# A change to a kernel

A Trainium2 kernel in raw Bass. Each change is traced through the code before it is run; then its result is given, and at the end why.

## The inputs

The reference program's inputs, by name, type and shape:

~~~text
L0_attn_a_hidden_states: float32 [2, 512, 256]
L0_attn_a_x_proj_w: float32 [48, 256]
L0_attn_a_dt_proj_w: float32 [256, 16]
L0_attn_a_dt_proj_b: float32 [256]
L0_attn_a_A_log: float32 [256, 16]
L0_attn_a_D: float32 [256]
L0_attn_b_gamma: float32 [256]
L0_attn_b_Wq: float32 [256, 2048]
L0_attn_b_Wkv: float32 [256, 256]
L0_attn_b_Wo: float32 [2048, 256]
L0_ffn_gate_w: float32 [16, 256]
L0_ffn_Wg: float32 [16, 256, 128]
L0_ffn_Wu: float32 [16, 256, 128]
L0_ffn_Wd: float32 [16, 128, 256]
L0_ffn_sWg: float32 [256, 256]
L0_ffn_sWu: float32 [256, 256]
L0_ffn_sWd: float32 [256, 256]
L1_attn_a_Wq: float32 [2048, 256]
L1_attn_a_Wk: float32 [512, 256]
L1_attn_a_Wv: float32 [512, 256]
L1_attn_a_Wo: float32 [256, 2048]
L1_attn_b_wq: float32 [256, 2048]
L1_attn_b_wk: float32 [256, 2048]
L1_attn_b_wv: float32 [256, 2048]
L1_attn_b_wo: float32 [2048, 256]
L1_ffn_gate_w: float32 [64, 256]
L1_ffn_w_gate: float32 [64, 256, 176]
L1_ffn_w_up: float32 [64, 256, 176]
L1_ffn_w_down: float32 [64, 176, 256]
L1_ffn_sw_gate: float32 [256, 352]
L1_ffn_sw_up: float32 [256, 352]
L1_ffn_sw_down: float32 [352, 256]
~~~

## The kernel

This version passes the check below. Parts that the changes do not touch are left out, as marked.

~~~python
import math
import concourse.bass as bass
from concourse import mybir
F32 = mybir.dt.float32
BF16 = mybir.dt.bfloat16
F32R = mybir.dt.float32r
ALU = mybir.AluOpType
ACT = mybir.ActivationFunctionType
AX = mybir.AxisListType
P = 128
T, H = 1024, 256
SEQ = 512
NSEQ = T // SEQ
NT, NC = T // P, H // P
# ... lines 15 to 19 left out
NU0 = NE0 + 2
# ... lines 21 to 28 left out
class Count:
    def __init__(self, nc, name, prime=0, sem=None):
        self.sem = nc.alloc_semaphore(f"{name}_{nc.next_id()}") if sem is None else sem
        self.prime = prime
class Area:
    def __init__(self, nc, low, high):
        self.nc, self.low, self.high = nc, low, high
    def take(self, name, shape, dtype, top=False):
        size = math.prod(shape[1:]) * (2 if dtype == BF16 else 4)
        size = -(-size // 32) * 32
        assert self.low + size <= self.high, (name, size, self.low, self.high)
        if top:
            self.high -= size
            at = self.high
        else:
            at = self.low
            self.low += size
        return self.nc.alloc_sbuf_tensor_at(f"{name}_{self.nc.next_id()}", shape, dtype, offset=at)
class Stage:
    def __init__(self, nc, g, nr, older):
        self.nc, self.g, self.nr, self.counts, self.bodies = nc, g, nr, [], {}
        self.next = None
        for c in older.counts if older else ():
            nc.release_semaphore(c.sem)
# ... lines 53 to 55 left out
    def areas(self):
        z3, z2, z1, z4 = (Area(self.nc, low, high) for low, high in self.g.zones)
# ... lines 58 to 84 left out
def wait(eng, count, n, i=0, per=0):
    if isinstance(i, int):
        n += i * per
        if n > 0:
            eng.wait_ge(count.sem, n + count.prime)
    else:
        assert n + count.prime > 0, (count.sem, n)
        eng.wait_ge(count.sem, i * per + (n + count.prime))
# ... lines 93 to 102 stand in the diff
        return range(s * NT // 2, (s + 1) * NT // 2)
    def wait_xt(self, eng, s):
        wait(eng, self.kept[s], NC)
    def wait_parts(self, eng, s):
        wait(eng, self.c["low"], NC * (s + 1))
    def wait_xn(self, eng):
        wait(eng, self.c["normed"], NT)
    def stats(self, dve, s):
        g, c = self.g, self.c
        for t in self.tiles(s):
            if self.after and t % 2 == 0:
                wait(dve, *self.after(t))
# ... lines 115 to 118 left out
    def root(self, act, s):
        g, c, cut = self.g, self.c, slice(s * NT // 2, (s + 1) * NT // 2)
        wait(act, c["moments"], (s + 1) * NT // 2)
        if self.again:
            op = act.activation(g.std[:, cut], g.mv[:, cut, 1], ACT.Sqrt, scale=1.0 + EPS, bias=g.eps2[:, 0:1])
        else:
            op = act.activation(g.std[:, cut], g.mv[:, cut, 1], ACT.Sqrt, bias=g.eps[:, 0:1])
        op.then_inc(c["rooted"].sem, 1)
    def normalise(self, dve, s):
        g, c, cut = self.g, self.c, slice(s * NT // 2, (s + 1) * NT // 2)
        wait(dve, c["rooted"], s + 1)
        dve.reciprocal(g.rstd[:, cut], g.std[:, cut]).then_inc(c["over"].sem, 1)
        wait(dve, c["over"], s + 1)
        wait(dve, c["moments"], (s + 1) * NT // 2)
        for t in self.tiles(s):
            dve.tensor_scalar(g.xn[:, t, :], g.x[:, t, :], g.mv[:, t, 0:1], g.rstd[:, t:t + 1],
                              ALU.subtract, ALU.mult).then_inc(c["normed"].sem, 1)
    def turns(self, pe, s):
        g = self.g
        for c in range(NC):
            for t in self.tiles(s):
                wait(pe, self.c["normed"], t + 1)
                at = t % (NT // 2) * P
                pe.transpose(self.turn(s, c)[:, at:at + P], g.xn[:, t, c * P:(c + 1) * P], g.ident[:, :]) \
                    .then_inc(self.c["turned"].sem, 1)
    def keep(self, eng, s, c, on_vector=False):
        src, dst = self.turn(s, c), self.g.xt[:, c, s * SEQ:(s + 1) * SEQ]
        gamma = None if self.gamma is None else self.gamma[:, c:c + 1]
        wait(eng, self.c["turned"], (s * NC + c + 1) * (NT // 2))
        if not on_vector:
            op = eng.activation(dst, src, ACT.Copy) if gamma is None else \
                eng.activation(dst, src, ACT.Copy, scale=gamma)
        else:
# ... lines 152 to 169 stand in the diff
def selective_scan(st, g, d):
    c = st.c = {n: st.count(n) for n in (
        "loaded", "projected", "rows", "split", "dt", "own", "size", "relu", "nega", "minus", "e", "lg", "over",
        "ready", "spread_b", "spread_c", "copied", "decay", "driven", "state", "read", "summed", "gated", "turned",
        "selected", "paced", "left")}
    HALF = 2 * N_STATE
    A3 = 3 * HALF
    _, _, early, _ = st.areas()
# ... lines 178 to 192 left out
    lost = early.take("lost", [P, NC, T], F32)
    delta = late.take("delta", [P, NC, T], F32)
    du = late.take("du", [P, NC, T], F32)
    drive = late.take("drive", [P, 2, T], F32)
    state = late.take("state", [P, 2, T], F32)
    term = late.take("term", [P, 2, T], F32)
    cs = late.take("cs", [P, 2, T], F32)
# ... lines 200 to 207 stand in the diff
    LAST = N_STATE // 2 - 1
    def seq(s):
        return slice(s * SEQ, (s + 1) * SEQ)
    @st.sync
    def _(sp):
        sp.dma_start(xw[:, :, :], d["xw"]).then_inc(c["loaded"].sem, 16)
        sp.dma_start(dtw[:, :], d["dtw"]).then_inc(c["loaded"].sem, 16)
# ... lines 215 to 217 left out
    def _(pool):
# ... lines 219 to 221 left out
        def read(i, u):
# ... lines 223 to 225 left out
            for s in range(NSEQ):
                wait(pool, c["state"], 2 * u + s + 1, i, 4)
                pool.tensor_tensor(term[:, k, seq(s)], state[:, k, seq(s)], cs[:, k, seq(s)], ALU.mult) \
# ... lines 229 to 235 left out
    def _(pe):
# ... lines 237 to 241 left out
        for s in range(NSEQ):
            for kc in range(NC):
                last = pe.matmul(acc[0:XROWS, seq(s)], xw[:, kc, :],
                                 g.xt[:, kc, seq(s)], start=(kc == 0), stop=(kc == NC - 1))
            last.then_inc(c["projected"].sem, 1)
        pe.wait_ge(c["rows"].sem, 2)
        for dc in range(NC):
            for s in range(NSEQ):
                pe.matmul(wide[:, dc, seq(s)], dtw[:, dc * P:(dc + 1) * P],
# ... lines 251 to 254 left out
        def spread(i, u, n):
            for which in range(2):
# ... lines 257 to 260 left out
                for s in range(NSEQ):
                    row = 2 * i + (n + which * N_STATE)
                    at = slice(row, row + 1) if isinstance(i, int) else bass.ds(row, 1)
                    lhs = pick[:, at, :].rearrange("p o m -> p (o m)")
                    last = pe.matmul(wide[:, which, seq(s)], lhs, stack[:, seq(s)], start=True, stop=True)
# ... lines 266 to 272 left out
        pe.wait_ge(c["split"].sem, 1)
# ... lines 274 to 293 left out
        for dc in range(NC):
            for t in range(NT):
                pe.wait_ge(c["gated"].sem, NSEQ * dc + t // 4 + 1)
                pe.transpose(wide[:, t // 4, (t % 4) * H + dc * P:(t % 4) * H + (dc + 1) * P],
                             mixed[:, dc, t * P:(t + 1) * P], g.ident[:, :]).then_inc(c["turned"].sem, 1)
    @st.scalar
    def _(act):
        norm.root(act, 0)
        norm.root(act, 1)
        for k in range(NC):
            norm.keep(act, 0, k)
        for s in range(NSEQ):
            act.wait_ge(c["projected"].sem, s + 1)
            act.activation(rows[:, seq(s)], acc[0:XROWS, seq(s)], ACT.Copy).then_inc(c["rows"].sem, 1)
# ... lines 308 to 310 left out
        for dc in range(NC):
            act.wait_ge(c["dt"].sem, 2 * dc + 2)
            act.activation(size[:, dc, :], wide[:, dc, :], ACT.Abs, bias=bias[:, dc:dc + 1]) \
                .then_inc(c["size"].sem, 1)
            act.activation(relu[:, dc, :], wide[:, dc, :], ACT.Relu, bias=bias[:, dc:dc + 1]) \
                .then_inc(c["relu"].sem, 1)
            act.wait_ge(c["size"].sem, dc + 1)
            act.activation(e[:, dc, :], size[:, dc, :], ACT.Exp, scale=-1.0).then_inc(c["e"].sem, 1)
# ... lines 319 to 321 left out
            act.activation(size[:, dc, :], lg[:, dc, :], ACT.Exp, scale=-1.0).then_inc(c["over"].sem, 1)
        act.wait_ge(c["minus"].sem, 1)
        def decays(i, dc, n):
# ... lines 325 to 333 left out
            act.activation(cs[:, u % 2, :], wide[:, 1, :], ACT.Copy).then_inc(c["copied"].sem, 1)
# ... lines 335 to 342 left out
    def _(dve):
# ... lines 344 to 363 left out
        dve.tensor_copy(stack[2 * HALF:A3, :], rest[2 * HALF:A3, :]).then_inc(c["split"].sem, 1)
        dve.wait_ge(c["nega"].sem, 1)
        dve.tensor_scalar(nega[:, :, :], nega[:, :, :], -1.0, None, ALU.mult).then_inc(c["minus"].sem, 1)
        for dc in range(NC):
# ... lines 368 to 374 left out
            dve.tensor_tensor(du[:, dc, :], delta[:, dc, :], g.xt[:, dc, :], ALU.mult).then_inc(c["ready"].sem, 1)
        dve.wait_ge(c["ready"].sem, NC)
        def scan(i, dc, n):
# ... lines 378 to 380 left out
            dve.tensor_tensor(drive[:, k, :], du[:, dc, :], wide[:, 0, :], ALU.mult).then_inc(c["driven"].sem, 1)
            wait(dve, c["driven"], u + 1, i, 2)
            for s in range(NSEQ):
                wait(dve, c["read"], 2 * u - 3 + s, i, 4)
                wait(dve, c["decay"], 2 * u + s + 1, i, 4)
                dve.tensor_tensor_scan(state[:, k, seq(s)], decay[:, seq(s)], drive[:, k, seq(s)], 0.0,
                                       ALU.mult, ALU.add).then_inc(c["state"].sem, 1)
        def gate(dc):
            wait(dve, c["summed"], (dc + 1) * N_STATE)
            for s in range(NSEQ):
                dve.scalar_tensor_tensor(mixed[:, dc, seq(s)], g.xt[:, dc, seq(s)], dvec[:, dc:dc + 1],
                                         acc[:, seq(s)], ALU.mult, ALU.add).then_inc(c["gated"].sem, 1)
# ... lines 393 to 401 left out
        for t in range(0, NT, 2):
            dve.wait_ge(c["turned"].sem, NT + t + 2)
            x2 = g.x[:, t:t + 2, :].rearrange("p a h -> p (a h)")
            dve.tensor_tensor(x2, x2, wide[:, t // 4, (t % 4) * H:(t % 4 + 2) * H], ALU.add) \
                .then_inc(c["left"].sem, 1)
            if t == NT // 2 - 2:
                st.next.norm.stats(dve, 0)
def mixture(st, g, d, free, prior):
    c = st.c = {n: st.count(n) for n in (
        "loaded", "full_0", "full_1", "full_2", "full_3", "logits", "gates", "own", "w_high", "w_low",
        "inner", "silu", "prod", "high", "low", "down", "added")}
# ... lines 413 to 415 left out
    UNITS = NSEQ * NU0
    TURN = 3
    HALF = NT // NSEQ
    _, z2, z3, z4 = st.areas()
    parts = Area(st.nc, z3.high - 12 * 1024, g.zones[2][1])
    z3.high = parts.low
    w_parts = parts.take("w_parts", [P, NU0, 2 * W], F32R)
    router = z3.take("router", [P, NC, NE0], F32)
    raw = z3.take("raw", [P, 4, W], F32)
    silu = z3.take("silu", [P, 2, SEQ], F32)
    inner = z3.take("inner", [P, 2, SEQ], F32)
    inner_hi = z3.take("inner_hi", [P, 2, SEQ], F32R)
    inner_lo = z3.take("inner_lo", [P, 2, SEQ], F32R)
# ... lines 429 to 432 left out
    weight = z4.take("weight", [P, NT, NU0], F32, top=True)
# ... lines 434 to 437 left out
    def outs(u):
        return g.banks[:, 4 + 2 * (u % 2):6 + 2 * (u % 2), :].rearrange("p a (b h) -> p (a b) h", b=2)
    def after(t):
        return c["added"], 2 * ((t // HALF + 1) * NU0 - 1) + t % HALF // 2 + 1
    st.after = after
    st.nearly = (c["added"], 2 * (UNITS - 1))
    st.turned_first, st.wide_last = True, False
    norm = st.norm = Norm(st, g, lambda s, k: g.banks[:, (6 if s else 4) + k, :], after=prior.after)
    @st.sync
    def _(sp):
# ... lines 448 to 450 left out
        for n in range(NU0):
# ... lines 452 to 454 left out
    def _(pe):
        def logits(s):
            pe.wait_ge(c["loaded"].sem, 16)
            norm.wait_xt(pe, s)
            if s == 1:
                wait(pe, c["added"], 2 * (TURN - 1) + 2)
            elif prior.wide_last:
                wait(pe, *prior.after(NT - 1))
            for t in norm.tiles(s):
                at = t % HALF * NE0
                for kc in range(NC):
                    last = pe.matmul(g.banks[:, 6 - 2 * s, at:at + NE0], g.xt[:, kc, t * P:(t + 1) * P],
                                     router[:, kc, :], start=(kc == 0), stop=(kc == NC - 1))
            last.then_inc(c["logits"].sem, 1)
        def gate_up(u):
            s, n = u // NU0, u % NU0
            wait(pe, c["w_low"], n + 1)
            wait(pe, c["prod"], u - 1)
            cut = slice(s * SEQ, (s + 1) * SEQ)
            for which in range(2):
                to = g.banks[:, 2 * (u % 2) + which, :]
                for kc in range(NC):
                    col = slice((which * NC + kc) * FF0, (which * NC + kc + 1) * FF0)
                    pe.matmul(to, w_high(n)[:, col], g.xh[:, kc, cut], start=(kc == 0), stop=False)
                    pe.matmul(to, w_high(n)[:, col], g.xl[:, kc, cut], start=False, stop=False)
                    last = pe.matmul(to, w_low(n)[:, col], g.xh[:, kc, cut], start=False, stop=(kc == NC - 1))
            last.then_inc(c["inner"].sem, 1)
        def down(u):
            n, k = u % NU0, u % 2
            wait(pe, c["low"], u + 1)
            wait(pe, c["added"], 2 * (u - 1))
            for t in range(HALF):
                cut = slice(t * P, (t + 1) * P)
                pe.matmul(outs(u)[:, t, :], inner_hi[:, k, cut], w_high(n)[:, GU:], start=True, stop=False)
                pe.matmul(outs(u)[:, t, :], inner_hi[:, k, cut], w_low(n)[:, GU:], start=False, stop=False)
                last = pe.matmul(outs(u)[:, t, :], inner_lo[:, k, cut], w_high(n)[:, GU:], start=False, stop=True)
# ... lines 491 to 498 stand in the diff
                wait(pe, c["added"], 2 * (TURN - 1))
# ... lines 500 to 507 stand in the diff
            if u == 0:
                wait(pe, *prior.after(NT - 1))
                st.joined(pe)
            if u + 1 < UNITS:
                gate_up(u + 1)
            if u == 1:
# ... lines 514 to 523 stand in the diff
        def split(n):
            wait(act, full[n % 4], 16 * (n // 4 + 1))
            if n == 2:
                wait(act, *prior.after(NT - 1))
                st.joined(act)
            act.activation(w_high(n), raw[:, n % 4, :], ACT.Copy).then_inc(c["w_high"].sem, 1)
        def gates(s):
            act.wait_ge(c["logits"].sem, s + 1)
            act.activation(score[:, s * HALF:(s + 1) * HALF, :].rearrange("p t e -> p (t e)"),
                           g.banks[:, 6 - 2 * s, 0:HALF * NE0], ACT.Sigmoid).then_inc(c["gates"].sem, 1)
        if not prior.turned_first:
            norm.root(act, 0)
        split(0)
# ... lines 537 to 542 stand in the diff
        for u in range(UNITS):
            if u + 2 < NU0:
                split(u + 2)
            wait(act, c["inner"], u + 1)
            wait(act, c["prod"], u - 1)
            act.activation(silu[:, u % 2, :], g.banks[:, 2 * (u % 2), :], ACT.Silu).then_inc(c["silu"].sem, 1)
# ... lines 549 to 557 stand in the diff
                gates(1)
                act.preload_act_table(ACT.Silu)
            if u == NU0 + 1:
                st.next.norm.root(act, 0)
                act.preload_act_table(ACT.Silu)
            if u == NU0 + TURN:
                st.next.norm.parts_scalar(act, 0)
    @st.gpsimd
    def _(pool):
        st.joined(pool)
        for n in range(NU0):
            wait(pool, c["w_high"], n + 1)
            pool.tensor_tensor(w_low(n), raw[:, n % 4, :], w_high(n).bitcast(F32), ALU.subtract) \
                .then_inc(c["w_low"].sem, 1)
    @st.vector
    def _(dve):
# ... lines 574 to 578 left out
        def route(s):
            cut = slice(s * HALF, (s + 1) * HALF)
# ... lines 581 to 587 left out
            link(dve.scalar_tensor_tensor(left[:, cut, :], left[:, cut, :], 0.0, score[:, cut, :], ALU.is_lt, ALU.mult))
# ... lines 589 to 591 left out
            link(dve.tensor_scalar(total[:, cut], total[:, cut], ROUTED_SCALE, None, ALU.mult))
            link(dve.tensor_tensor(weight[:, cut, 0:NE0], left[:, cut, :],
                                   total[:, cut].unsqueeze(2).broadcast_to([P, HALF, NE0]), ALU.mult))
        def product(u):
            wait(dve, c["silu"], u + 1)
            wait(dve, c["low"], u - 1)
            dve.tensor_tensor(inner[:, u % 2, :], silu[:, u % 2, :], g.banks[:, 2 * (u % 2) + 1, :], ALU.mult) \
                .then_inc(c["prod"].sem, 1)
        def inner_low(u):
            wait(dve, c["high"], u + 1)
            dve.tensor_tensor(inner_lo[:, u % 2, :], inner[:, u % 2, :], inner_hi[:, u % 2, :].bitcast(F32),
                              ALU.subtract).then_inc(c["low"].sem, 1)
        def add(u):
            s, n = u // NU0, u % NU0
            wait(dve, c["down"], u + 1)
            for t in range(HALF):
# ... lines 608 to 610 left out
                last = dve.scalar_tensor_tensor(x, outs(u)[:, t, :], weight[:, s * HALF + t, n:n + 1], x,
                                                ALU.mult, ALU.add)
                if t % 2 == 1:
                    last.then_inc(c["added"].sem, 1)
        if not prior.turned_first:
            norm.normalise(dve, 0)
        norm.stats(dve, 1)
        if not prior.turned_first:
# ... lines 619 to 633 stand in the diff
            if u == NU0:
# ... lines 635 to 641 stand in the diff
    UNITS = HEADS * NSEQ
    U = 4 if kv_every == 4 else 2
    BODY = U * NSEQ
    LOOPS = HEADS // U - 1
    KVSLOTS = 2 if kv_every == 1 else 1
    NQ = SEQ // P
    groups = [[0, 1], [2, 3]] if window else [[0, 1], [2], [3]]
    NG = len(groups)
# ... lines 650 to 670 left out
    c = st.c = {n: st.count(n, p) for n, p in (
# ... lines 672 to 677 left out
        ("turned", 8), ("pt_v", 8), ("pt_a", 8), ("values", 6), ("okept", 4), ("left", 0))}
    wq_full, kv_full = (c["wq_even"], c["wq_odd"]), (c["kv_even"], c["kv_odd"])
    PAIRED = kv_every == 1
    PTW = 2 * P if window else SEQ
# ... lines 682 to 691 left out
    wk_lo = (z3 if PAIRED else z4).take("wk_lo", [P, KVSLOTS, NC, P], F32R, top=PAIRED)
    ropes = z4.take("ropes", [P, 2, 2, SEQ], F32)
    mask1 = z4.take("mask1", [P, 2, P], F32)
    mask = z4.take("mask", [P, 2, P], BF16)
    q_parts = [z3.take("q_" + n, [P, NSEQ, SEQ], F32R) for n in ("hi", "lo")]
    k_parts = [z3.take("k_" + n, [P, NSEQ, SEQ], F32R) for n in ("hi", "lo")]
    v = z3.take("v", [P, NSEQ, NQ, 2 * P if PAIRED else P], F32)
    if PAIRED:
        wv_hi = z3.take("wv_hi", [P, NC, 2 * P], F32R, top=PAIRED)
        wv_lo = z3.take("wv_lo", [P, NC, 2 * P], F32R, top=PAIRED)
    prob = z3.take("prob", [P, NSEQ, WIDTH], F32)
    pt = z3.take("pt", [P, NSEQ, NQ, PTW], F32)
    peak = z4.take("peak", [P, NSEQ, NQ], F32)
    sums = z4.take("sums", [P, NSEQ, NQ], F32)
    recip = z4.take("recip", [P, NSEQ, NQ], F32)
# ... lines 707 to 713 stand in the diff
    WO = HEADS // 2
    swap, cosed = (g.xn[:, 4 * a:4 * a + 4, :].rearrange("p (b t) h -> p b (t h)", b=2) for a in range(2))
    def cosed_at(i, m, r):
        if isinstance(i, int) and i * BODY + m == 0:
            return o[:, HEADS - 1, r * SEQ:(r + 1) * SEQ]
        return cosed[:, r % 2, :]
    s_bank = [banks[:, j, :] for j in range(NG)]
    t_bank = [banks[:, 3 + j, :] for j in range(2)]
    p_bank = [banks[:, 5 + j, :] for j in range(2)]
    o_bank = banks[:, 7, :]
    v_bank = banks[:, 2, :] if VBANK else o_bank
# ... lines 725 to 729 left out
    def value_steps(i, n):
        if not PAIRED:
# ... lines 732 to 736 left out
    def _(sp):
        def load(i, h):
            at = bass.ds(i * U + h, 1) if not isinstance(i, int) else slice(i * U + h, i * U + h + 1)
# ... lines 740 to 744 left out
            if has_kv(NSEQ * h) and kv_every < HEADS:
                kvh = h // kv_every
                at = bass.ds(i * (U // kv_every) + kvh, 1)
                if PAIRED:
# ... lines 749 to 768 left out
    def _(pe):
        for n in ("proj", "vproj", "scores", "turned", "values"):
            pe.sem_inc(c[n].sem, c[n].prime)
        def rope_unit(i, m, which):
# ... lines 773 to 783 left out
            cut = slice(s * SEQ, (s + 1) * SEQ)
            for kc in range(NC):
                pe.matmul(p_bank[r % 2], hi[:, kc, :], g.xh[:, kc, cut], start=(kc == 0), stop=False)
                pe.matmul(p_bank[r % 2], hi[:, kc, :], g.xl[:, kc, cut], start=False, stop=False)
                last = pe.matmul(p_bank[r % 2], lo[:, kc, :], g.xh[:, kc, cut], start=False, stop=(kc == NC - 1))
            last.then_inc(c["proj"].sem, 1)
        def value_unit(i, m):
# ... lines 791 to 796 left out
            for t in range(NQ):
                for kc in range(NC):
                    last = pe.matmul(v_bank[:, t * P:(t + 1) * P],
                                     g.xt[:, kc, s * SEQ + t * P:s * SEQ + (t + 1) * P],
                                     wkv[:, kvh % KVSLOTS, 1, kc, :], start=(kc == 0), stop=(kc == NC - 1))
            last.then_inc(c["vproj"].sem, 1)
        def value_step(i, q):
# ... lines 804 to 806 left out
            for j in range(2):
                at = s * SEQ + (2 * half + j) * P
                to = v_bank[:, j * 2 * P:(j + 1) * 2 * P]
                for kc in range(NC):
                    x_hi, x_lo = (part[:, kc, at:at + P] for part in (g.xh, g.xl))
# ... lines 812 to 815 left out
        def score(i, m, gi):
# ... lines 817 to 821 left out
            for t in groups[gi]:
                out = s_bank[gi][:, psum_col[t]:psum_col[t] + len(keys[t]) * P]
                n = max(len(keys[t]), 2) * P
                wide = s_bank[gi][:, psum_col[t]:psum_col[t] + n]
                q_hi, q_lo = (part[:, s, t * P:(t + 1) * P] for part in q_parts)
                k_hi, k_lo = (part[:, s, keys[t][0] * P:keys[t][0] * P + n] for part in k_parts)
                pe.matmul(wide, q_hi, k_hi, start=True, stop=False)
                pe.matmul(wide, q_hi, k_lo, start=False, stop=False)
                pe.matmul(wide, q_lo, k_hi, start=False, stop=False)
# ... lines 831 to 834 left out
        def turn(i, n, gi):
            s = n % NSEQ
            if gi < NPOOL:
                wait(pe, c["normed"], NPOOL * n + gi + 1, i, NPOOL * BODY)
            else:
                wait(pe, c["normed_v"], n + 1, i, BODY)
            j = NG * n + gi - 2
            cnt, at, per = turned_by(j // NG, j % NG)
            wait(pe, cnt, at, i, per)
            at = 0
            for t in groups[gi]:
                for x in range(len(keys[t])):
                    last = pe.transpose(t_bank[(NG * n + gi) % 2][:, at:at + P],
                                        prob[:, s, cols[t] + x * P:cols[t] + (x + 1) * P], g.ident[:, :])
                    at += P
            last.then_inc(c["turned"].sem, 1)
# ... lines 851 to 918 left out
        wait(pe, *prior.nearly)
        rope_unit(0, 0, 0)
        wait(pe, *prior.after(NT - 1))
# ... lines 922 to 954 left out
    def move_turned(eng, i, n, gi):
        s = n % NSEQ
        wait(eng, c["turned"], NG * n + gi + 1, i, NG * BODY)
        wait(eng, c["values"], n - 1, i, BODY)
        at = 0
        for t in groups[gi]:
            m = len(keys[t])
            src = t_bank[(NG * n + gi) % 2][:, at:at + m * P].rearrange("p (k q) -> p k q", q=P)
            if window:
                at_pt = (keys[t][0] + t) * P
                dst = pt[:, s].rearrange("p x n -> p (x n)")[:, at_pt:at_pt + m * P] \
                    .rearrange("p (k q) -> p k q", q=P)
            else:
                dst = pt[:, s, keys[t][0]:keys[t][-1] + 1, t * P:(t + 1) * P]
            if mover[gi] == "v":
                last = eng.tensor_copy(dst, src)
            else:
                last = eng.activation(dst, src, ACT.Copy)
# ... lines 973 to 975 left out
    def _(act):
        for n in ("swapped", "part_high", "expd", "pt_a", "okept", "vkept", "wq_high", "wk_high", "wv_high"):
            act.sem_inc(c[n].sem, c[n].prime)
        def weights_high(i, m):
# ... lines 980 to 982 left out
            act.activation(wq_hi[:, h % 2], wq[:, h % 2], ACT.Copy).then_inc(c["wq_high"].sem, 1)
            wait(act, wo_full[h % 2], 16 * (h // 2) + 16, i, 16 * U // 2)
            act.activation(wo_hi[:, head_at(i, h), :], wo[:, h % 2:h % 2 + 1, :], ACT.Copy) \
                .then_inc(c["wo_high"].sem, 1)
            if has_kv(m) and (kv_every < HEADS or m == 0):
# ... lines 988 to 990 left out
                act.activation(wk_hi[:, kvh % KVSLOTS], wkv[:, kvh % KVSLOTS, 0], ACT.Copy) \
                    .then_inc(c["wk_high"].sem, 1)
        def swap_halves(i, m, which):
            r = before(m, "rope") + which
            wait(act, c["proj"], r + 1, i, per_rope)
            wait(act, c["rotated"], r - 1, i, per_rope)
            act.activation(swap[0:P // 2, r % 2, :], p_bank[r % 2][P // 2:P, :], ACT.Copy)
            act.activation(swap[P // 2:P, r % 2, :], p_bank[r % 2][0:P // 2, :], ACT.Copy) \
                .then_inc(c["swapped"].sem, 1)
        def value_weights_high(i, h):
# ... lines 1001 to 1003 left out
            act.activation(wv_hi[:, :, k * P:(k + 1) * P], wkv[:, k, 1], ACT.Copy).then_inc(c["wv_high"].sem, 1)
        def keep_values(i, q):
# ... lines 1006 to 1008 left out
            act.activation(v[:, s, 2 * half:2 * half + 2, :].rearrange("p t n -> p (t n)"), v_bank, ACT.Copy) \
                .then_inc(c["vkept"].sem, 1)
        def rope_high(i, m, which):
# ... lines 1012 to 1014 left out
            act.activation((k_parts if which else q_parts)[0][:, m % NSEQ, :], cosed_at(i, m, r), ACT.Copy) \
                .then_inc(c["part_high"].sem, 1)
        def exps(i, m, gi):
            s = m % NSEQ
            wait(act, c["peak"], NG * m + gi + 1, i, NG * BODY)
            wait(act, c["turned"], NG * (m - 2) + gi + 1, i, NG * BODY)
# ... lines 1021 to 1025 left out
        def slot(i, n):
# ... lines 1027 to 1036 left out
            if PAIRED and n % 4 in (1, 2) and live(n + 4 - n % 4):
# ... lines 1038 to 1044 left out
            if live(n + 3):
                swap_halves(i, n + 3, 0)
                if kv(n + 3):
                    swap_halves(i, n + 3, 1)
            if live(n):
# ... lines 1050 to 1052 left out
                at = bass.ds(i * U + h, 1) if not static else slice(i * U + h, i * U + h + 1)
                act.activation(o[:, at, s * SEQ:(s + 1) * SEQ].rearrange("p a n -> p (a n)"), o_bank,
                               ACT.Copy).then_inc(c["okept"].sem, 1)
            for q in value_steps(i, n)[1:]:
                keep_values(i, q)
            if not PAIRED and live(n + 2) and kv(n + 2):
# ... lines 1059 to 1061 left out
                act.activation(v[:, m % NSEQ].rearrange("p t n -> p (t n)"), v_bank, ACT.Copy) \
                    .then_inc(c["vkept"].sem, 1)
        def o_high(u):
            wait(act, c["proj"], before(BODY, "rope") + LOOPS * per_rope)
            wait(act, c["okept"], UNITS // 2 + 1 if u == 0 else UNITS - 1 if u < NT else UNITS)
            wait(act, c["o_used"], u - 1)
            act.activation(high_half(u), o_half(u).rearrange("p (a h) n -> p a h n", a=2), ACT.Copy) \
                .then_inc(c["o_high"].sem, 1)
        if not prior.turned_first:
            norm.root(act, 0)
        st.joined(act)
# ... lines 1073 to 1080 stand in the diff
        norm.parts_scalar(act, 1)
        for n in range(-2, 0):
            slot(0, n)
        with act.Fori(0, LOOPS) as i:
            for n in range(BODY):
                slot(i, n)
        for n in range(BODY):
            slot(LOOPS, n)
            if n in (BODY - 3, BODY - 2):
                o_high(n - (BODY - 3))
        for u in range(2, 2 * NT):
            o_high(u)
            if u == 11:
                st.next.norm.root(act, 0)
            if u == 14:
                st.next.norm.parts_scalar(act, 0)
    @st.vector
    def _(dve):
        if not prior.turned_first:
            norm.normalise(dve, 0)
        norm.stats(dve, 1)
        if not prior.turned_first:
# ... lines 1103 to 1105 left out
        dve.tensor_scalar(mask[:, :, :], mask1[:, :, :], NEG, None, ALU.mult) \
# ... lines 1107 to 1118 left out
        def recips(i, m, gi):
            s = m % NSEQ
            wait(dve, c["expd"], NG * m + gi + 1, i, NG * BODY)
            cut = slice(groups[gi][0], groups[gi][-1] + 1)
            dve.reciprocal(recip[:, s, cut], sums[:, s, cut]).then_inc(c["recip"].sem, 1)
        def rope_low(i, m, which):
# ... lines 1125 to 1128 left out
            dve.tensor_tensor(lo[:, s, :], cosed_at(i, m, r), hi[:, s, :].bitcast(F32), ALU.subtract) \
                .then_inc(c["part_low"].sem, 1)
        def rotate(i, m, which):
# ... lines 1132 to 1134 left out
            dve.tensor_tensor(cosed_at(i, m, r), p_bank[r % 2], ropes[:, which, 0, :], ALU.mult) \
                .then_inc(c["cosed"].sem, 1)
            dve.tensor_tensor(swap[:, r % 2, :], swap[:, r % 2, :], ropes[:, which, 1, :], ALU.mult) \
                .then_inc(c["sined"].sem, 1)
        def slot(i, n):
# ... lines 1140 to 1149 left out
            if live(n + 1):
# ... lines 1151 to 1153 left out
                for t in groups[-1]:
                    row = prob[:, s, cols[t]:cols[t] + len(keys[t]) * P]
                    last = dve.tensor_scalar(row, row, recip[:, s, t:t + 1], None, ALU.mult)
# ... lines 1157 to 1166 left out
                out_low(i, n + 4)
        def out_low(i, m):
            h = m // NSEQ
            wait(dve, c["wo_high"], h + 1, i, U)
            dve.tensor_tensor(wo_lo[:, head_at(i, h), :], wo[:, h % 2:h % 2 + 1, :],
                              wo_hi[:, head_at(i, h), :].bitcast(F32), ALU.subtract).then_inc(c["wo_low"].sem, 1)
        def o_low(u):
            wait(dve, c["o_high"], u + 1)
# ... lines 1175 to 1183 stand in the diff
            slot(0, n)
        with dve.Fori(0, LOOPS) as i:
            for n in range(BODY):
                slot(i, n)
        for n in range(BODY):
            slot(LOOPS, n)
            if n in (BODY - 3, BODY - 2):
                o_low(n - (BODY - 3))
        def add_out(pair):
            dve.wait_ge(c["o_used"].sem, 4 * (pair + 1))
            x2 = g.x[:, 2 * pair:2 * pair + 2, :].rearrange("p a h -> p (a h)")
            dve.tensor_tensor(x2, x2, banks[:, pair, :], ALU.add).then_inc(c["left"].sem, 1)
        for u in range(2, 2 * NT):
# ... lines 1197 to 1199 left out
            if u == 9:
                st.next.norm.stats(dve, 0)
            if u == 12:
                st.next.norm.normalise(dve, 0)
            if u == 15:
                st.next.norm.parts_vector(dve, 0)
        add_out(NT // 2 - 1)
    @st.gpsimd
    def _(pool):
        for n in ("rotated", "wq_low", "wk_low", "wv_low"):
            pool.sem_inc(c[n].sem, c[n].prime)
        def weights_low(i, m):
            h = m // NSEQ
            wait(pool, c["wq_high"], h + 1, i, U)
            pool.tensor_tensor(wq_lo[:, h % 2], wq[:, h % 2], wq_hi[:, h % 2].bitcast(F32), ALU.subtract) \
                .then_inc(c["wq_low"].sem, 1)
            if has_kv(m) and (kv_every < HEADS or m == 0):
# ... lines 1217 to 1219 left out
                pool.tensor_tensor(wk_lo[:, k], wkv[:, k, 0], wk_hi[:, k].bitcast(F32), ALU.subtract) \
                    .then_inc(c["wk_low"].sem, 1)
        def norms(i, m, gi):
# ... lines 1223 to 1225 left out
            for t in groups[gi]:
                part = prob[:, s, cols[t]:cols[t] + len(keys[t]) * P]
                last = pool.tensor_scalar(part, part, recip[:, s, t:t + 1], None, ALU.mult)
            last.then_inc(c["normed"].sem, 1)
        def value_weights_low(i, h):
            k = h % 2
            cut = slice(k * P, (k + 1) * P)
            wait(pool, c["wv_high"], h + 1, i, 2)
            pool.tensor_tensor(wv_lo[:, :, cut], wkv[:, k, 1], wv_hi[:, :, cut].bitcast(F32), ALU.subtract) \
# ... lines 1235 to 1241 left out
        def slot(i, n):
# ... lines 1243 to 1250 left out
            if PAIRED and n % 4 in (1, 2) and live(n + 4 - n % 4):
# ... lines 1252 to 1265 left out
def capacity_mixture(st, g, d, prior, free, opened, out=None):
    c = st.c = {n: st.count(n, p) for n, p in (
        ("loaded", 0), ("own_v", 0), ("logits", 0), ("shared_w", 0), ("peak", 0), ("expd", 0), ("masked", 0),
# ... lines 1269 to 1273 left out
        ("kept0", 4), ("kept1", 4), ("inner", 4), ("silu", 4), ("acted", 4), ("turned", 4), ("moved", 4),
        ("down", 4), ("split", 4), ("summed", 4), ("chain", 0), ("parted", 0), ("added", 0), ("stored", 0))}
# ... lines 1276 to 1327 left out
    banks = g.banks[:, 4:8, :]
# ... lines 1329 to 1331 left out
    norm = st.norm = Norm(st, g, lambda s, k: banks[:, (2 if s else 0) + k, :], after=prior.after)
    st.after = lambda t: (c["added"], t // 2 + 1)
    st.nearly = (c["added"], 1)
    st.turned_first, st.wide_last = False, False
# ... lines 1336 to 1370 left out
    def _(pe):
        for n in ("inner", "down", "gathered", "weighed", "spread0", "spread1", "turned", "summed"):
            pe.sem_inc(c[n].sem, c[n].prime)
        def logits(s):
            norm.wait_xt(pe, s)
            for t in norm.tiles(s):
                for kc in range(NC):
                    last = pe.matmul(banks[:, 0, t * NE1:(t + 1) * NE1], g.xt[:, kc, t * P:(t + 1) * P],
                                     router[:, kc, :], start=(kc == 0), stop=(kc == NC - 1))
            last.then_inc(c["logits"].sem, 1)
# ... lines 1381 to 1404 left out
        wait(pe, *prior.after(NT - 1))
# ... lines 1406 to 1469 left out
        def turn(i, n):
            wait(pe, c["acted"], n + 1, i, BODY)
            wait(pe, c["split"], n, i, BODY)
            for j in range(2):
                last = pe.transpose(b_turn[:, j * P:(j + 1) * P], acted[:, j * HF1:(j + 1) * HF1], g.ident[:, :])
            last.then_inc(c["turned"].sem, 1)
# ... lines 1476 to 1484 left out
        def sum_up(i, n):
            k = n % 2
            wait(pe, c["split"], n + 1, i, BODY)
# ... lines 1488 to 1519 left out
    def _(act):
        for n in ("buffered", "silu", "moved", "kept1"):
            act.sem_inc(c[n].sem, c[n].prime)
        def shared_silu(n):
            act.wait_ge(c["sinner"].sem, n + 1)
            wait(act, c["sprod"], n - 1)
            act.activation(shsilu[:, n % 2, :], b_sh[:, (n % 2) * 2, :], ACT.Silu).then_inc(c["ssilu"].sem, 1)
# ... lines 1527 to 1543 left out
        for n in range(2, NSH * NSEQ):
            shared_silu(n)
            if n == 3:
                norm.wait_xn(act)
                act.activation(x_hi[:, :, :], g.xn[:, :, :], ACT.Copy).then_inc(c["xpart"].sem, 1)
            shared_high(n)
        def slot(i, n):
            if live(i, n):
                wait(act, c["inner"], n + 1, i, BODY)
                wait(act, c["acted"], n, i, BODY)
                act.activation(silu[:, :], b_inner[:, 0:FF1], ACT.Silu).then_inc(c["silu"].sem, 1)
# ... lines 1555 to 1560 left out
            if live(i, n):
                wait(act, c["turned"], n + 1, i, BODY)
# ... lines 1563 to 1570 left out
            if live(i, n + 1):
# ... lines 1572 to 1574 left out
                act.activation(pickt[:, m % 2, SEQ:T], b_spread, ACT.Copy).then_inc(c["kept1"].sem, 1)
# ... lines 1576 to 1584 left out
    def _(pool):
        st.joined(pool)
        pool.wait_ge(c["shared_w"].sem, 32)
        for n, (w, hi, lo) in enumerate(((shgu, shgu_hi, shgu_lo), (shd, shd_hi, shd_lo))):
# ... lines 1589 to 1591 left out
            pool.tensor_tensor(lo, w, hi.bitcast(F32), ALU.subtract).then_inc(c["sw_low"].sem, 1)
        for n in range(NSH * NSEQ):
# ... lines 1594 to 1596 left out
            pool.tensor_tensor(shin_lo[:, j, cut], shinner[:, n % 2, :], shin_hi[:, j, cut].bitcast(F32),
                               ALU.subtract).then_inc(c["slow"].sem, 1)
    @st.vector
    def _(dve):
# ... lines 1601 to 1609 left out
        def shared_product(n):
            dve.wait_ge(c["ssilu"].sem, n + 1)
            wait(dve, c["slow"], n - 1)
            dve.tensor_tensor(shinner[:, n % 2, :], shsilu[:, n % 2, :],
                              b_sh[:, (n % 2) * 2 + 1, :], ALU.mult).then_inc(c["sprod"].sem, 1)
# ... lines 1615 to 1623 left out
        dve.wait_ge(c["logits"].sem, 2)
# ... lines 1625 to 1640 left out
        link(dve.scalar_tensor_tensor(wrest[:, :, :], left[:, :, 0:NE1], 0.0, score[:, :, 0:NE1],
                                      ALU.is_lt, ALU.mult))
# ... lines 1643 to 1649 left out
        link(dve.tensor_tensor(wrest[:, :, :], wrest[:, :, :], wpart[:, :, :], ALU.subtract))
        link(dve.tensor_copy(wpart[:, :, :], wrest[:, :, :]))
        dve.tensor_copy(wparts[:, :, :, 1], wpart[:, :, :])
        link(dve.tensor_tensor(wrest[:, :, :], wrest[:, :, :], wpart[:, :, :], ALU.subtract))
# ... lines 1654 to 1656 left out
        link(dve.tensor_scalar(place[:, :, :].rearrange("p t e -> p (t e)"), banks[:, 1, :], 1.0, 2.0 * CAP,
                               ALU.add, ALU.min))
        link(dve.tensor_tensor(place[:, :, :], place[:, :, :], maskb[:, :, :], ALU.mult))
        shared_product(5)
        dve.wait_ge(c["xpart"].sem, 1)
        dve.tensor_tensor(x_lo[:, :, :], g.xn[:, :, :], x_hi[:, :, :].bitcast(F32), ALU.subtract) \
# ... lines 1663 to 1665 left out
        def picks(i, m):
            wait(dve, c["spread1"], m - 1, i, BODY)
            at = bass.ds((BODY * i + m) * GE, GE) if not isinstance(i, int) \
                else slice((BODY * i + m) * GE, (BODY * i + m + 1) * GE)
# ... lines 1670 to 1673 left out
        def pairs(i, q, half):
            if half == 0:
                wait(dve, c["gathered"], q, i, HALF)
            at = bass.ds((BODY * i + 2 * q) * GE, 2 * GE) if not isinstance(i, int) \
                else slice((BODY * i + 2 * q) * GE, (BODY * i + 2 * q + 2) * GE)
            cut = slice(half * NT // 2, (half + 1) * NT // 2)
# ... lines 1680 to 1683 left out
        def slot(i, n):
            if n % 2 == 0 and live(i, n + 2):
                pairs(i, (n + 2) // 2, 0)
            if live(i, n):
                wait(dve, c["silu"], n + 1, i, BODY)
                wait(dve, c["turned"], n, i, BODY)
                dve.tensor_tensor(acted[:, :], silu[:, :], b_inner[:, FF1:2 * FF1], ALU.mult) \
                    .then_inc(c["acted"].sem, 1)
            if live(i, n + 1):
# ... lines 1693 to 1695 left out
                dve.tensor_copy(pickt[:, m % 2, 0:SEQ], b_spread).then_inc(c["kept0"].sem, 1)
                wait(dve, c["weighed"], m + 1, i, BODY)
                wait(dve, c["split"], m - 1, i, BODY)
                dve.tensor_tensor_reduce(out=wtmp[:, m % 2, :], in0=b_weight, in1=own[:, :], scale=1.0, scalar=0.0,
                                         op0=ALU.mult, op1=ALU.add, accum_out=wslot[:, m % 2:m % 2 + 1]) \
# ... lines 1701 to 1703 left out
            if live(i, n):
# ... lines 1705 to 1708 left out
                dve.tensor_scalar(y[:, :], b_out, wslot[:, k:k + 1], None, ALU.mult).then_inc(c["chain"].sem, 1)
                dve.tensor_scalar(yparts[:, k, 0, :], b_out, wslot[:, k:k + 1], None, ALU.mult) \
                    .then_inc(c["chain"].sem, 1)
                wait(dve, c["chain"], 2 * n + 2, i, 2 * BODY)
                dve.tensor_tensor(yparts[:, k, 1, :], y[:, :], yparts[:, k, 0, :].bitcast(F32), ALU.subtract) \
                    .then_inc(c["split"].sem, 1)
# ... lines 1715 to 1728 left out
        for t in range(0, NT, 2):
# ... lines 1730 to 1732 left out
            if t == NT // 2 - 2 and st.next:
                st.next.norm.stats(dve, 0)
class Shared:
    pass
def hybrid_layers_kernel(nc, ins, out):
    g = Shared()
    low, high = -(-nc.sbuf_base // 64) * 64, nc.sbuf_usable_end // 32 * 32
    kept = Area(nc, low, high)
    g.x = kept.take("x", [P, NT, H], F32)
    g.xn_r = Area(nc, kept.low, high).take("xn_r", [P, NT, H], F32R)
    g.xn = kept.take("xn", [P, NT, H], F32)
    g.xt = kept.take("xt", [P, NC, T], F32)
    g.xh = kept.take("xh", [P, NC, T], F32R)
    g.xl = kept.take("xl", [P, NC, T], F32R)
    g.ident = kept.take("ident", [P, P], F32)
    g.identb = kept.take("identb", [P, P], BF16)
    g.zeros = kept.take("zeros", [P, SEQ], BF16)
    g.bn = kept.take("bn", [P, NT, 6], F32)
    g.mv = kept.take("mv", [P, NT, 2], F32)
    g.std = kept.take("std", [P, NT], F32)
    g.rstd = kept.take("rstd", [P, NT], F32)
    g.eps = kept.take("eps", [P, 1], F32)
    g.eps2 = kept.take("eps2", [P, 1], F32)
    g.one = kept.take("one", [P, 1], F32)
    g.gamma = kept.take("gamma", [P, NC], F32)
    cuts = [kept.low + kb * 1024 for kb in (0, 46, 78, 142)] + [high]
# ... lines 1759 to 1764 stand in the diff
        selective_scan(scan, g, ins)
        mix_a = scan.next = Stage(nc, g, 1, None)
        mixture(mix_a, g, ins, free=(scan.c["ready"], NC), prior=scan)
        mqa = mix_a.next = Stage(nc, g, 2, scan)
        attention(mqa, g, ins, mix_a, "mqa", kv_every=HEADS, window=False, gamma=g.gamma, again=True)
        mix_b = mqa.next = Stage(nc, g, 3, mix_a)
        mixture(mix_b, g, ins, free=(mqa.c["okept"], HEADS * NSEQ), prior=mqa)
        gqa = mix_b.next = Stage(nc, g, 4, mqa)
        attention(gqa, g, ins, mix_b, "gqa", kv_every=4, window=False)
        cap_a = gqa.next = Stage(nc, g, 5, mix_b)
        capacity_mixture(cap_a, g, ins, gqa, free=(gqa.c["okept"], HEADS * NSEQ), opened=(gqa.c["o_used"], 2 * NT))
        mha = cap_a.next = Stage(nc, g, 6, gqa)
        attention(mha, g, ins, cap_a, "mha", kv_every=1, window=True)
        cap_b = mha.next = Stage(nc, g, 7, cap_a)
        capacity_mixture(cap_b, g, ins, mha, free=(mha.c["okept"], HEADS * NSEQ), opened=(mha.c["o_used"], 2 * NT), out=out)
        @block.sync
        def _(sp):
            for s in range(NSEQ):
                cut = slice(s * NT // 2, (s + 1) * NT // 2)
                sp.dma_start(g.x[:, cut, :], ins["x"][:, cut, :]).then_inc(g.arrived[s].sem, 16)
            sp.dma_start(g.ident[:, :], ins["ident"]).then_inc(loaded.sem, 16)
            sp.dma_start(g.gamma[:, :], ins["gamma"]).then_inc(loaded.sem, 16)
# ... lines 1787 to 1846 left out
def kernel(**inputs):
# ... lines 1848 to 1861 left out
    arrays["gamma"] = a["L0_attn_b_gamma"].reshape(NC, P).T
# ... lines 1863 to 1877 left out
    arrays["w0"] = np.concatenate([chunks(gate).reshape(NU0, P, -1), chunks(up).reshape(NU0, P, -1), down], 2)
# ... lines 1879 to 1923 left out
~~~

## The check

Each version is built for the chip and then run in the instruction-level simulator with its race detector on. The run must end, and the outputs must be finite and agree with the reference within bounds. A version can fail by a data race, a semaphore race, a deadlock, NaN or inf, wrong values, a read of memory that it has not written, or a refusal by the build. The simulator fills memory that was never written with NaN and refuses most reads of bytes that still belong to an earlier tile.

## Change 1, to the kernel above

~~~diff
--- before.py
+++ after.py
@@ -93,10 +93,13 @@
 class Norm:
     TOTALS = {"stats": NT, "moments": NT, "rooted": NSEQ, "over": NSEQ, "normed": NT, "turned": NT * NC,
               "kept_first": NC, "kept_second": NC, "high": NC * NSEQ, "low": NC * NSEQ}
-    def __init__(self, st, g, turn, after=None, gamma=None, again=False, split=True):
-        self.g, self.turn, self.after, self.gamma, self.again, self.split = g, turn, after, gamma, again, split
+    def __init__(self, st, g, turn, after=None, gamma=None, again=False, xt=True, xt_first=True):
+        self.g, self.turn, self.after, self.gamma, self.again = g, turn, after, gamma, again
+        self.xt, self.xt_first = xt, xt_first
         earlier = {n: st.nr for n in self.TOTALS}
         earlier["high"] = earlier["low"] = max(st.nr - 1, 0)
+        earlier["kept_first"] = earlier["kept_second"] = g.keeping
+        g.keeping += xt
         self.c = {n: Count(st.nc, n, earlier[n] * total, g.norm[n]) for n, total in self.TOTALS.items()}
         self.kept = [self.c["kept_first"], self.c["kept_second"]]
     def tiles(self, s):
@@ -152,18 +155,27 @@
             op = eng.tensor_copy(dst, src) if gamma is None else eng.tensor_scalar(dst, src, gamma, None, ALU.mult)
         op.then_inc(self.kept[s].sem, 1)
     def high(self, act, s, c):
-        g, cut = self.g, slice(s * SEQ, (s + 1) * SEQ)
-        wait(act, self.kept[s], c + 1)
-        act.activation(g.xh[:, c, cut], g.xt[:, c, cut], ACT.Copy).then_inc(self.c["high"].sem, 1)
+        src, dst = self.turn(s, c), self.g.xh[:, c, s * SEQ:(s + 1) * SEQ]
+        wait(act, self.c["turned"], (s * NC + c + 1) * (NT // 2))
+        op = act.activation(dst, src, ACT.Copy) if self.gamma is None else \
+            act.activation(dst, src, ACT.Copy, scale=self.gamma[:, c:c + 1])
+        op.then_inc(self.c["high"].sem, 1)
     def low(self, dve, s, c):
         g, cut = self.g, slice(s * SEQ, (s + 1) * SEQ)
         wait(dve, self.c["high"], s * NC + c + 1)
-        dve.tensor_tensor(g.xl[:, c, cut], g.xt[:, c, cut], g.xh[:, c, cut].bitcast(F32), ALU.subtract) \
-            .then_inc(self.c["low"].sem, 1)
+        src, high, dst = self.turn(s, c), g.xh[:, c, cut].bitcast(F32), g.xl[:, c, cut]
+        op = dve.tensor_tensor(dst, src, high, ALU.subtract) if self.gamma is None else \
+            dve.scalar_tensor_tensor(dst, src, self.gamma[:, c:c + 1], high, ALU.mult, ALU.subtract)
+        op.then_inc(self.c["low"].sem, 1)
     def parts_scalar(self, act, s):
-        for c in range(NC):
-            self.keep(act, s, c)
-            self.high(act, s, c)
+        for kept in (True, False) if self.xt_first else (False, True):
+            for c in range(NC):
+                if not kept:
+                    self.high(act, s, c)
+                elif self.xt:
+                    if not self.xt_first:
+                        wait(act, self.c["low"], s * NC + c + 1)
+                    self.keep(act, s, c)
     def parts_vector(self, dve, s):
         for c in range(NC):
             self.low(dve, s, c)
@@ -200,8 +212,7 @@
     mixed = late.take("mixed", [P, NC, T], F32)
     acc, decay = (g.banks[:, 2 * j:2 * j + 2, :].rearrange("p s n -> p (s n)") for j in range(2))
     wide = g.banks[:, 4:8, :].rearrange("p (k s) n -> p k (s n)", k=2)
-    norm = Norm(st, g, lambda s, k: wide[:, k, s * SEQ:(s + 1) * SEQ], after=lambda t: (g.arrived[t // (NT // 2)], 16),
-                split=False)
+    norm = Norm(st, g, lambda s, k: wide[:, k, s * SEQ:(s + 1) * SEQ], after=lambda t: (g.arrived[t // (NT // 2)], 16))
     st.after = lambda t: (c["left"], t // 2 + 1)
     st.turned_first, st.wide_last = False, True
     bias, dvec, alog = vecs[:, 0:NC], vecs[:, NC:2 * NC], vecs[:, 2 * NC:].rearrange("p (c n) -> p c n", c=NC)
@@ -491,8 +502,8 @@
             last.then_inc(c["down"].sem, 1)
         if not prior.turned_first:
             norm.turns(pe, 0)
+        logits(0)
         norm.wait_parts(pe, 0)
-        logits(0)
         gate_up(0)
         for u in range(UNITS):
             if u == TURN:
@@ -500,8 +511,6 @@
                 norm.turns(pe, 1)
             if u == TURN + 1:
                 logits(1)
-            if u == NU0 - 1:
-                norm.wait_parts(pe, 1)
             if u == NU0 + TURN:
                 wait(pe, c["added"], 2 * (u - 1))
                 st.next.norm.turns(pe, 0)
@@ -514,10 +523,13 @@
                 pe.wait_ge(c["gates"].sem, 1)
             if u == TURN:
                 norm.wait_xt(pe, 1)
+                norm.wait_parts(pe, 1)
             if u == TURN + 1:
                 pe.wait_ge(c["gates"].sem, 2)
             if u == NU0 + TURN:
-                st.next.norm.wait_xt(pe, 0)
+                st.next.norm.wait_parts(pe, 0)
+                if st.next.norm.xt:
+                    st.next.norm.wait_xt(pe, 0)
             down(u)
     @st.scalar
     def _(act):
@@ -537,6 +549,9 @@
         if not prior.turned_first:
             norm.parts_scalar(act, 0)
         split(1)
+        if prior.turned_first:
+            act.preload_act_table(ACT.Sqrt)
+        norm.root(act, 1)
         act.preload_act_table(ACT.Sigmoid)
         gates(0)
         act.preload_act_table(ACT.Silu)
@@ -549,9 +564,6 @@
             wait(act, c["prod"], u + 1)
             wait(act, c["down"], u - 1)
             act.activation(inner_hi[:, u % 2, :], inner[:, u % 2, :], ACT.Copy).then_inc(c["high"].sem, 1)
-            if u == 0:
-                norm.root(act, 1)
-                act.preload_act_table(ACT.Silu)
             if u == TURN:
                 norm.parts_scalar(act, 1)
             if u == TURN + 1:
@@ -619,15 +631,15 @@
             norm.parts_vector(dve, 0)
         st.joined(dve)
         dve.memset(weight[:, :, NE0:], 1.0)
+        norm.normalise(dve, 1)
         product(0)
         inner_low(0)
         route(0)
-        norm.normalise(dve, 1)
         for u in range(1, UNITS):
             product(u)
             inner_low(u)
             add(u - 1)
-            if u == TURN + 1:
+            if u == TURN:
                 norm.parts_vector(dve, 1)
             if u == TURN + 2:
                 route(1)
@@ -635,7 +647,7 @@
                 st.next.norm.stats(dve, 0)
             if u == NU0 + 2:
                 st.next.norm.normalise(dve, 0)
-            if u == NU0 + TURN + 1:
+            if u == NU0 + TURN:
                 st.next.norm.parts_vector(dve, 0)
         add(UNITS - 1)
 def attention(st, g, d, prior, name, kv_every, window, gamma=None, again=False):
@@ -707,7 +719,8 @@
     o_low = Area(st.nc, z1.low, z1.high).take("o_low", [P, HEADS, T], F32R)
     o = z1.take("o", [P, HEADS, T], F32)
     banks = g.banks
-    norm = st.norm = Norm(st, g, lambda s, k: banks[:, (0 if s else 6) + k, :], after=prior.after, gamma=gamma, again=again)
+    norm = st.norm = Norm(st, g, lambda s, k: banks[:, (0 if s else 6) + k, :], after=prior.after, gamma=gamma, again=again,
+                          xt=not PAIRED, xt_first=False)
     st.after = lambda t: (c["left"], t // 2 + 1)
     st.turned_first, st.wide_last = True, False
     wo_full = (c["wo_even"], c["wo_odd"])
@@ -1073,8 +1086,13 @@
         weights_high(0, 0)
         if not prior.turned_first:
             norm.parts_scalar(act, 0)
-        swap_halves(0, 0, 0)
-        norm.root(act, 1)
+        if prior.turned_first:
+            act.preload_act_table(ACT.Sqrt)
+            swap_halves(0, 0, 0)
+            norm.root(act, 1)
+        else:
+            norm.root(act, 1)
+            swap_halves(0, 0, 0)
         swap_halves(0, 0, 1)
         if PAIRED:
             value_weights_high(0, 0)
@@ -1175,9 +1193,9 @@
             half = o_half(u).rearrange("p (a h) n -> p a h n", a=2)
             to = o_low_half(u).rearrange("p (a h) n -> p a h n", a=2)
             dve.tensor_tensor(to, half, high_half(u).bitcast(F32), ALU.subtract).then_inc(c["o_low"].sem, 1)
+        norm.normalise(dve, 1)
         out_low(0, 0)
         rotate(0, 0, 0)
-        norm.normalise(dve, 1)
         rotate(0, 0, 1)
         norm.parts_vector(dve, 1)
         for n in range(-2, 0):
@@ -1759,6 +1777,7 @@
     g.zones = list(zip(cuts, cuts[1:]))
     loaded, g.arrived = Count(nc, "loaded"), [Count(nc, "arrived_first"), Count(nc, "arrived_second")]
     g.norm = {n: nc.alloc_semaphore(f"norm_{n}_{nc.next_id()}") for n in Norm.TOTALS}
+    g.keeping = 0
     g.cleared, g.left = Count(nc, "cleared"), [Count(nc, "left_even"), Count(nc, "left_odd")]
     with nc.psum_tensor("banks", [P, 8, SEQ], F32) as g.banks, nc.Block() as block:
         scan = Stage(nc, g, 0, None)
~~~

### Trace

1. The diff, in its order.
 - `Norm.__init__`: drops `split`, adds `xt`/`xt_first`; kept semaphores are primed from `g.keeping`.
 - `high`/`low`: read PSUM `turn(s, c)` instead of `g.xt`; gamma is applied in each. `parts_scalar`: new order of `keep` and `high`.
 - Scan norm: `split=False` removed.
 - Mixture PE: `logits(0)` before `wait_parts(0)`; parts waits move to `u == TURN` and `NU0 + TURN`, xt made conditional.
 - Mixture ACT: `root(1)` goes before `gates(0)`. Mixture DVE: `normalise(1)` before `product(0)`, `parts_vector` one unit earlier.
 - Attention: `xt=not PAIRED, xt_first=False`; `root(1)` and `normalise(1)` move earlier. Kernel: `g.keeping = 0`.

2. Do the kept counts still match? Norms are built in stage order: scan 0, mix_a 1, mqa 2, mix_b 3, gqa 4, cap_a 5, mha 6 with `xt=False`, cap_b 6. With NC = 2, cap_b waits for 12+2 = 14, and six norms left 12 plus its own two. High and low keep their prime of `nr - 1`: every norm but the scan's still raises them. The counts agree.

3. Are the new operands legal? `high` is an ACT read of fp32 PSUM with an SBUF [P,1] scale. `low` has `src` in PSUM and `high` in SBUF; with gamma the `scalar_tensor_tensor` adds only a pointer scalar. The Trainium skill's PSUM page allows a VectorE instruction one PSUM tensor input, and pointer scalars do not count. Outputs stay F32R in SBUF. Legal.

4. Do ACT and DVE ever read one bank at once? The PSUM page counts read against read as a collision too. With `xt_first=True` ACT issues keep 0, keep 1, high 0, high 1; `low(0)` waits for high 1 in count, after keep 0 on the FIFO queue. ACT may then be in bank c=1 while DVE is in bank c=0. With `xt_first=False`: high 0, high 1, wait low 1, keep 0, wait low 2, keep 1. Each bank has one reader at a time. PE writes are closed by the `turned` wait in `high`, and DVE inherits it through `high`.

5. Mixture start. `turn(0, k)` is banks 4 and 5, and `logits(0)` writes bank 6 - 0 = 6. So the loss of `wait_parts(0)` in front of it does not touch the transposes. Bank 6's older readers under attention (`swap_halves` and `rotate` on `p_bank`) precede DVE's `normalise(0)` at u==12, on which the awaited kept values rest; after the scan, `wide_last` gives `prior.after(NT - 1)`. `down(0)` into banks 4 and 5 comes behind `wait_parts(0)`. Closed.

6. Mixture at u = TURN = 3. PE waits added 4, so `add(1)` has left banks 6 and 7; turns(1) fill them; `gate_up(4)`; then xt(1) and parts(1), low count 4; then `down(3)` writes 6 and 7. Is there a cycle? DVE at u=3 does `product(3)`, `inner_low(3)`, `add(2)` (down 3, issued at PE's u=2), then `parts_vector(1)`. ACT at u=3 does silu, the high copy, `parts_scalar(1)`. Nothing awaits `down(3)`. Had `parts_vector` stayed at TURN + 1 it would sit behind `add(3)` and lock; the diff moves it. `logits(1)` then goes to bank 4 after added 6, so `add(2)` is out of it. The removed `wait_parts(1)` at NU0-1 is covered by this earlier one.

7. Mixture at u = NU0 + 3, next norm an attention: turn(0) is banks 6 and 7. PE waits added 2*(u-1), so add(u-2) is complete. PE then waits parts(0) and, because keep now follows low, xt(0), before `down(u)`. DVE does add(u-1) first, needing only down(u-1), then low 0 and 1; ACT keep waits on those. No cycle, and no write into a bank still read.

8. Earlier `root(1)` in the mixture: ACT waits moments 8 from DVE's `stats(1)`, which waits the prior stage's adds. These need no ACT work of this stage. DVE `normalise(1)` waits rooted 2 before `product(0)`; PE's gate_up(0) is not involved. It writes `g.xn` tiles 4..7: `stats(1)` had to see the last `left`, after `o_used` 16, so attention's PE reads are over. Closed.

9. Attention start. For mqa and gqa, ACT waits proj 1 in `swap_halves(0, 0, 0)`, then does root(1); `rope_unit(0, 0, 0)` is first on PE after `prior.nearly` and no printed wait ties it to `rotate`. DVE `normalise(1)` then gets rooted. For mha root comes first, needing only moments. `normalise(1)` writes xn tiles 4..7, the `cosed` space; m = 0 uses `o[:, HEADS - 1, ...]` instead, so `rotate(0, 0, r)` does not collide. `out_low` needs `wo_high` only.

10. Attention's turn(1) is banks 0 and 1, later `s_bank`. Can `score` overwrite them before keep(1)? Scores use q and k parts, whose high halves come from ACT after `parts_scalar(act, 1)` in its FIFO; that includes the keeps. Turn(0) banks 6 and 7 versus `p_bank[1]` = bank 6: in mqa and gqa xt(0) was awaited in step 7; mha has no keep, only low.

11. Does mha need `g.xt`? `value_step` takes `g.xh` and `g.xl`; `value_unit` reads `g.xt` in the unpaired form. What awaits xt(1) in `value_unit` is in the left-out lines. Parts(1) used to imply it and does not now; the printed lines neither open nor close this.

12. Capacity mixture, unchanged text: turn(0, 0) is banks[:, 0], physical bank 4, and `logits(0)` also writes `banks[:, 0]`, with `wait_xt` the only wait in its body. Can it overtake high or low? In the attention tail ACT does `parts_scalar` at u==14, before `o_high(15)`, so PE's last projection follows the highs. DVE does `parts_vector(0)` at u==15, before `add_out(NT // 2 - 1)`. PE's printed `wait(pe, *prior.after(NT - 1))` awaits that add, so a `logits(0)` behind it is ordered after low. The call site is left out; a call ahead of that line without `wait_parts` would be a race on bank 4.

13. Forecast: every printed reuse of a transpose bank gets its parts or xt wait, and the DVE moves match the PE waits, so no cycle appears. The riskiest new access is DVE's `low` on the turn banks against the next PE write. In the mixture, `norm.wait_parts(pe, 1)` before `down(3)` closes it; in the capacity stage, the order of `add_out` behind `parts_vector` does so only if the call stands after the printed wait. The remaining risk is a race there or on `g.xt` in `value_unit`. A pass is more likely.

Verdict before the run: it passes the check (chance of passing: 68 in 100).

### Result

The version passed the check. It also gave the right result on a Trainium2 chip.

## Why change 1 passed

A near version failed with a data race:

~~~text
PsumBankConflict: PSUM bank conflict (core 0): DVE READ(banks) and the earlier Activation READ(banks) both use PSUM bank 6, partitions 0-31, and nothing orders them: the earlier instruction is Activation instruction #191 and engine DVE is only synchronized with Activation instructions through #189.
Prior Instruction I-10528 : ACT Activation wait:S[norm_turned_91]>=36 out=[dt.float32@xt_55_56_set:[[2048, 128], [1, 512]]] in=[dt.float32@banks_set+3072:[[4096, 128], [1, 512]], 0, dt.float32@gamma_81_82_set:[[2, 128], [1, 1]], 0] func=ActivationFunctionType.Copy  update:S[norm_kept_first_92]++1
[cut]
~~~

From that version to this one:

~~~diff
--- before.py
+++ after.py
@@ -174,4 +174,6 @@
                     self.high(act, s, c)
                 elif self.xt:
+                    if not self.xt_first:
+                        wait(act, self.c["low"], s * NC + c + 1)
                     self.keep(act, s, c)
     def parts_vector(self, dve, s):
~~~

The place most easily broken is the transpose bank, which ACT and DVE now both read. Before the change `low` subtracted from `g.xt` in SBUF; now it reads `self.turn(s, c)` in PSUM. With `xt_first=False`, ACT issues high 0, high 1, then the keeps, and `keep` reads the same banks.

The line that holds it is `wait(act, self.c["low"], s * NC + c + 1)` before `self.keep(act, s, c)`. Keep 0 starts only after low 0 has left its bank, and keep 1 after low 1. DVE may then be in bank 7 while ACT is in bank 6.

The near version lacks just that wait. Its message names an ACT copy scaled by `gamma`, waiting for turned 36 and raising `norm_kept_first`. For mqa, nr = 2 primes turned at 32, and 32 + 4 is the wait of s = 0, c = 0, so this is `keep` in bank 6. The DVE reader is likely `low(0, 0)`, ordered after `high` only.

The rule comes from the message and from the Trainium skill's PSUM page: ScalarE and VectorE on one bank and quadrant collide, read against read included. With `xt_first=True` the keeps precede the highs on ACT's FIFO queue, so the wait for `high` covers them.

The trace in hindsight. The forecast was right. Step 4 decided it: it states the read-against-read rule and traces "high 0, high 1, wait low 1, keep 0, wait low 2, keep 1", which is the order the near version lacked. No step that bears on the result is found false; step 1 is too broad in saying that attention's `root(1)` moves earlier, since the diff moves it ahead of `swap_halves(0, 0, 0)` only where `prior.turned_first` is false, as step 9 says. The closing step, though, ranks `low` against the next PE write as riskiest, while the near version broke on keep against low.

Step 7 rests on an unprinted parity: NU0 must be even for `down(u-1)` to stay off banks 6 and 7. The simulator pass settles the doubts left open for this program: the `g.xt` read in `value_unit` (step 11) and the place of the capacity `logits(0)` call (step 12) give no reported race. The correct chip result is a separate observation.

To carry over. When a Vector instruction's source moves from an SBUF copy to the PSUM bank it came from, list every ScalarE access to that bank, reads included, and find the wait or queue order that separates each pair in every issue order the code can select.
